# A change to a kernel

A Trainium2 kernel in raw Bass. Each change is traced through the code before it is run; then its result is given, and at the end why.

## The inputs

From the reference program:

~~~python
kernel_name = 'mk_early_fusion_d1_tok_img768_r4_ad33c6'
~~~

The reference program's inputs, by name, type and shape:

~~~text
x: float32 [4, 3, 64, 64]
txt: float32 [4, 128, 192]
L0_tok_W0: float32 [64, 48]
L0_tok_b0: float32 [64]
L0_tok_W1: float32 [64, 192]
L0_tok_b1: float32 [64]
L0_tok_W2: float32 [64, 768]
L0_tok_b2: float32 [64]
L0_tok_Wf: float32 [192, 192]
L0_tok_bf: float32 [192]
L0_tok_idx0: int32 [4096]
L0_tok_idx1: int32 [1024]
L0_tok_idx2: int32 [256]
L0_attn_in_proj_w: float32 [384, 192]
L0_attn_conv_w: float32 [192, 1, 4]
L0_attn_conv_b: float32 [192]
L0_attn_dt_w: float32 [192, 192]
L0_attn_dt_b: float32 [192]
L0_attn_B_w: float32 [16, 192]
L0_attn_C_w: float32 [16, 192]
L0_attn_A_log: float32 [192, 16]
L0_attn_D_param: float32 [192]
L0_attn_out_w: float32 [192, 192]
L0_attn_ln_g: float32 [192]
L0_attn_ln_b: float32 [192]
L0_ffn_Wr: float32 [8, 192]
L0_ffn_Wi: float32 [8, 768, 192]
L0_ffn_bi: float32 [8, 768]
L0_ffn_Wo: float32 [8, 192, 768]
L0_ffn_bo: float32 [8, 192]
~~~

## The kernel

This version passes the check below. Parts that the changes do not touch are left out, as marked.

~~~python
from contextlib import ExitStack
import concourse.bass as bass
import numpy as np
from concourse import mybir
F32 = mybir.dt.float32
BF16 = mybir.dt.bfloat16
I32 = mybir.dt.int32
U32 = mybir.dt.uint32
ALU = mybir.AluOpType
ACT = mybir.ActivationFunctionType
AX_X = mybir.AxisListType.X
P = 128
NB = 4
C = 192
CB = C - P
NJ = 3
L = NJ * P
NT = NJ * NB
# ... lines 19 to 21 left out
N_IMG = 256
G0, G1, G2 = 32, 8, 2
S = 16
K = 4
U = 2 * L
E = 8
F = 768
FC = F // P
FH = F // 2
W_UA, W_UB, W_BI = 0, F, F + FH
W_DN = W_BI + FC
W_E = W_DN + FC * C + 2
# ... lines 34 to 39 left out
TOPK = 2
CW = C + CB
XW = CW + TOPK
# ... lines 43 to 49 stand in the diff
HALF = (P - 1) / 2
LOG1P_SCALE = 0.0051261021233726485
LOG1P_PAIRS = [(-2.32946677, 0.4346165), (-0.08503787, 3.2738333), (-1.43055841, 2.7158022), (1.00917879, 1.1116931)]
C_ID = 0
C_ROW = C_ID + P
C_NEG = C_ROW + 2 * S
C_E8 = C_NEG + 2
# ... lines 57 to 64 stand in the diff
T_HI = T_LO + P * TOPK * NT
T_TOK = T_HI + MT * TOPK * NT
T_UP = T_TOK + TOPK * NT
T_ONE = T_UP + P
N_TAB = T_ONE + P
H_W, H_CB, H_DTB, H_D, H_A = 0, 4, 5, 6, 7
N_CH = H_A + S
def constants():
    c = np.zeros((P, N_CST + N_TAB // 2), np.float32)
    c[:, C_ID:C_ID + P] = np.eye(P)
# ... lines 75 to 78 left out
        c[64 * pair + S:64 * pair + 3 * S, C_NEG] = -1
        c[64 * pair + 2 * S:64 * pair + 3 * S, C_NEG + 1] = -1
    c[:, C_E8:C_E8 + E] = np.arange(E)
# ... lines 82 to 88 stand in the diff
    return c
def routing_table():
    t = np.zeros((P, N_TAB), np.float32)
    t[:, T_LO:T_HI] = np.repeat(np.arange(P) - HALF, TOPK * NT)
    t[:, T_HI:T_TOK] = P * np.repeat(np.arange(MT), TOPK * NT)
    j, b = np.divmod(np.arange(NT), NB)
    t[:, T_TOK:T_UP] = np.tile(NJ * b + j + 1, TOPK)
    t[:, T_UP:T_ONE] = np.triu(np.ones((P, P)), 1)
    t[:, T_ONE:] = 1
    return (t.view(np.uint32) >> 16).astype(np.uint16).view(np.float32)
def interpolation(n_in, copies):
    pos = np.clip((np.arange(N_IMG) + 0.5) * (n_in / N_IMG) - 0.5, 0, n_in - 1)
# ... lines 101 to 109 left out
def build(nc, d, out):
    with ExitStack() as ctx:
        def sb(name, shape, dt=F32):
            return ctx.enter_context(nc.sbuf_tensor(name, shape, dt))
        def sem(name):
            return ctx.enter_context(nc.semaphore(name))
        cst = sb("cst", [P, N_CST])
# ... lines 117 to 136 left out
        bo = sb("bo", [P, C])
        w_all = sb("w_all", [P, E * W_E])
        h_tok = sb("h_tok", [P, NJ, NB, C])
        xn = sb("xn", [P, NJ, NB, C + E])
        x_cm = sb("x_cm", [P, NT * XF])
        u_cm = sb("u_cm", [P, 6 * L])
        z_cm = sb("z_cm", [P, 6 * L])
        dt_cm = sb("dt_cm", [P, 6 * L])
        dtu_cm = sb("dtu_cm", [P, 6 * L])
# ... lines 146 to 165 left out
        ends = sb("ends", [P, 1 + E])
# ... lines 167 to 169 left out
        tok_in = sb("tok_in", [P, MT], I32)
        tok_row = sb("tok_row", [P, MT], I32)
        texi = sb("texi", [1, MT], I32)
# ... lines 173 to 216 left out
        below, all_ones = tab[:, T_UP:T_ONE], tab[:, T_ONE:N_TAB]
        tables = decay[:, :, :].rearrange("p a c -> p (a c)")
        used = 0
        def table(parts, *dims):
            nonlocal used
            size = int(np.prod(dims))
            t = tables[0:parts, used:used + size]
            used += size
            if len(dims) == 1:
                return t
            names = "abc"[:len(dims)]
            return t.rearrange(f"p ({' '.join(names)}) -> p {' '.join(names)}", **dict(zip(names, dims)))
        idf = table(P, NT, TOPK)
# ... lines 230 to 246 stand in the diff
        xf = x_cm[:, 0:NT * XF].rearrange("p (t c) -> p t c", t=NT)
# ... lines 248 to 254 stand in the diff
        ps = ctx.enter_context(nc.psum_tensor("ps", [P, 8, 512], F32))
        def q3(t):
            return t.rearrange("p (q n) -> p q n", q=6)
# ... lines 258 to 265 stand in the diff
        ld_tok = sem("ld_tok")
        ld_in = sem("ld_in")
        ld_mix = sem("ld_mix")
# ... lines 269 to 344 left out
        shift_rdy = sem("shift_rdy")
        top_step = sem("top_step")
        route = sem("route")
# ... lines 348 to 353 stand in the diff
        h_final = sem("h_final")
        x_sent = sem("x_sent")
        xin_l = [sem(f"xin_l{q}") for q in range(NX)]
        xe_ps = sem("xe_ps")
        xe_rdy = sem("xe_rdy")
        up_rdy = sem("up_weights")
        dn_rdy = sem("down_weights")
        up_ps = sem("up_ps")
        hid_rdy = sem("hid_rdy")
# ... lines 363 to 370 stand in the diff
        NORMS = [(0, 2), (0, 0), (0, 1), (1, 0), (2, 0), (1, 1), (2, 1), (1, 2), (2, 2)]
        WARM = {"input weights": 10, "coarse levels": 2, "fine patches": 2, "patches": 7, "normed rows": 7, "convolution": 2,
                "first step": 10, "last rows": 11, "slots": 20, "bias rows": 1, "first tile": 4}
        STEPS = NJ * S
# ... lines 375 to 420 left out
        def expert_loop(eng, step):
            for i in range(NX):
                step(i, i)
            with eng.Fori(1, (MT - 2) // NX) as m:
                for q in range(NX):
                    step(m * NX + q, q)
            for i in range(NX * ((MT - 2) // NX), MT):
                step(i, i % NX)
        def is_at_least(i, n):
            return not isinstance(i, int) or i >= n
        def is_below(i, n):
            return not isinstance(i, int) or i < n
        ROUTE_CNT = 4
# ... lines 434 to 442 stand in the diff
            sp.dma_start(h_tok[:, 2, :, :], d["txt"].rearrange("b p c -> p b c")).then_inc(h_ready, 16)
            sp.dma_start(cst[:, :], d["cst"][:, 0:N_CST]).then_inc(ld_cst, 16)
            sp.dma_start(ip_a[:, :], d["ip_a"]).then_inc(ld_in, 16)
            for half in range(2):
                sp.dma_start(ip_b[CB * half:CB * half + CB, :], d["ip_b"]).then_inc(ld_in, 16)
            for dst, src in ((chan[:, :, :], d["chan"]), (w1T, d["w1T"]), (w2T, d["w2T"]), (w0T, d["w0T"]),
                             (b12[:, :], d["b12"]), (b0[:, :], d["b0"]), (wf_hi, d["wf_hi"]), (wf_lo, d["wf_lo"]),
                             (i12[0:64, :], d["i1"][0:64, 0:N_IMG]), (i12[64:80, :], d["i2"][0:16, 0:N_IMG])):
                sp.dma_start(dst, src).then_inc(ld_tok, 16)
            sp.dma_start(dw[:, :, :], d["dw"]).then_inc(ld_tok, 16)
            for dst, src in ((bc[:, :, 0:3 * S], d["bc"][:, :, 0, 0:3 * S]), (bc[:, :, 3 * S:4 * S], d["bc"][:, :, 1, 0:S]),
                             (ow[:, :, 0:C], d["ow"]), (wr[:, :, :], d["wr"]), (bo[:, :], d["bo"])):
                sp.dma_start(dst, src).then_inc(ld_mix, 16)
            by_channel = d["ln_gb"].rearrange("o g c -> c o g")
            for k in range(2):
                sp.dma_start(gb_c[:, 0, k:k + 1], by_channel[0:P, :, k]).then_inc(ld_mix, 16)
                for half in range(2):
                    sp.dma_start(gb_c[CB * half:CB * half + CB, 1, k:k + 1], by_channel[P:C, :, k]).then_inc(ld_mix, 16)
            sp.dma_start(ln_gb[:, :, :], d["ln_gb"].to_broadcast([P, 2, C])).then_inc(ld_mix, 16)
            def store_bc(n):
                sp.wait_ge(bc_copied, n + 1)
# ... lines 464 to 471 left out
            def broadcast_row(dst, row, signal):
                sp.dma_start(dst[:, 0:4 * P], bc_dram[row:row + 1, :].to_broadcast([P, 4 * P])).then_inc(signal, 16)
# ... lines 474 to 477 left out
            def broadcast_c(at):
                r = at % RING
                if at >= RING:
                    sp.wait_ge(hc_rdy, at - RING + 1)
                broadcast_row(c_sb[r], 2 * S * (at // S) + S + at % S, c_ready[r])
            def broadcast_b(at):
                if at >= 6:
                    sp.wait_ge(pool_driven, pool_drives(at - 6))
                broadcast_row(b_wide_sb, 2 * S * (at // S) + at % S, b_ready)
            def load_expert(e, piece, pieces):
                w = W_E // pieces
# ... lines 489 to 500 stand in the diff
            sp.wait_ge(bc_stored, 16 * 4)
            for at in range(RING):
                broadcast_c(at)
            broadcast_b(5)
            loaded = 0
            for at in range(RING, STEPS):
# ... lines 507 to 509 left out
                if at == S - 2:
                    sp.wait_ge(bc_stored, 16 * 8)
# ... lines 512 to 515 left out
                if at == S:
                    sp.wait_ge(xt_ready, 6)
                    sp.wait_ge(dtu_rdy, 3)
                if at == 2 * S + 7:
                    sp.wait_ge(summed, 2 * S + 1)
                    sp.dma_start(u_cm[:, 0:N_TAB // 2], d["cst"][:, N_CST:N_CST + N_TAB // 2]).then_inc(ld_tab, 16)
# ... lines 522 to 524 left out
            assert loaded == len(loads)
            sp.wait_ge(summed, STEPS)
            for e in range(E - LATE, E - 1):
                load_expert(e, 0, 1)
            send_rows(2)
            sp.wait_ge(route, ROUTE_GATES)
            for j in range(NJ):
# ... lines 532 to 543 stand in the diff
            def gather(dst, table, col, signal):
                pool.indirect_dma_start(dst, None, d[table], bass.IndirectOffsetOnAxis(
                    ap=gidx[:, col:col + 1].bitcast(U32), axis=0)).then_inc(signal, 16)
# ... lines 547 to 553 left out
            def add_shift(n):
                pool.wait_ge(xn_ready, n + 1)
                nc.gpsimd.tensor_tensor(h_tok[:, JS[n], :, :], h_tok[:, JS[n], :, :],
                                        ln_gb[:, 1:2, :].to_broadcast([P, NB, C]), ALU.add).then_inc(hb_rdy, 1)
# ... lines 558 to 578 left out
            for at in range(STEPS - 1):
# ... lines 580 to 586 left out
                nc.gpsimd.tensor_tensor(segments(hcs[at % 2]), inner(states[at % 2]), segments(c_sb[at % RING]),
                                        ALU.mult).then_inc(hc_rdy, 1)
# ... lines 589 to 595 stand in the diff
            def refill(i):
                pool.wait_ge(xe_ps, i - NX + 1)
                pool.wait_ge(gate_rdy, i - NX + 1)
# ... lines 599 to 616 stand in the diff
            def coarse_transposes():
                pe.wait_ge(rearr, 1)
# ... lines 619 to 637 left out
            def token_rows(n, bank, at):
                for i in range(2):
                    o = ps[:, bank, at + 4 * E * i:at + 4 * E * i + 4 * E]
                    for half in range(2):
                        b = 2 * half + i
                        nc.tensor.matmul(o[:, 2 * E * half:2 * E * half + 2 * E], xt_a[:, P * b:P * b + P], w_rt[:, 0, :],
                                         start=(half == 0), stop=False, skip_group_check=True)
                    mm = nc.tensor.matmul(o, xt_b[:, P * i:P * i + P], w_two[:, :, :].rearrange("p h e -> p (h e)"),
                                          start=False, stop=True, skip_group_check=True)
                mm.then_inc(rows_ps, 1)
# ... lines 648 to 763 left out
            def two(o):
# ... lines 765 to 794 left out
            def keep_warm(n, bank):
                for _ in range(n):
                    nc.tensor.matmul(ps[:, bank, 0:256], ident, cst[:, 0:256], start=True, stop=True)
# ... lines 798 to 856 left out
            def sum_states(at):
# ... lines 858 to 861 left out
                nc.tensor.matmul(sums[:, 0:4 * P], ident, hcs[at % 2][:, 0:4 * P], start=False, stop=at % S == S - 1,
                                 skip_group_check=True)
# ... lines 864 to 886 left out
            def out_projection(j, i):
                if i == 0:
                    pe.wait_ge(y_step, j + 1)
                for b in (i, 2 + i):
                    nc.tensor.matmul(attn_rows(j, b), y3[:, b, P * j:P * j + P], ow[:, 0, :], start=False, stop=False,
                                     skip_group_check=True)
# ... lines 893 to 898 left out
            def filler(n=1, bank=7):
                for _ in range(n):
                    nc.tensor.matmul(ps[:, bank, 256:512], ident, cst[:, 0:256], start=False, stop=True,
                                     skip_group_check=True)
# ... lines 903 to 964 left out
            pe.wait_ge(route, ROUTE_CNT)
            rank = ps[:, 6, 0:E * (NT + 1)]
            nc.tensor.matmul(rank, all_ones, run, start=True, stop=False, skip_group_check=True)
            nc.tensor.matmul(rank.rearrange("p (e t) -> p e t", e=E)[:, :, 0:NT], below, cnt[:, :, 1:NT + 1],
                             start=False, stop=True, skip_group_check=True).then_inc(cnt_ps, 1)
            keep_warm(WARM["slots"], 7)
            for k in (1, 0):
                pe.wait_ge(route, ROUTE_LO[1 - k])
                for t in range(NT * k, NT * k + NT):
                    mm = nc.tensor.matmul(ps[:, 7, 0:(2 + k) * MT].rearrange("p (w m) -> p w m", m=MT), at_lo[:, :, t],
# ... lines 975 to 981 stand in the diff
            mm.then_inc(gt_ps, 1)
            pe.wait_ge(gt_rdy, 1)
            keep_warm(WARM["bias rows"], 6)
            for b in range(NB):
                for j in range(2):
                    mm = nc.tensor.matmul(ps[:, b, 256 * j:256 * j + C], gate_t[32 * b:32 * b + E, P * j:P * j + P],
                                          bo[32 * b:32 * b + E, :], start=True, stop=True)
                mm.then_inc(bo_ps, 1)
            for b in range(NB):
                if b >= 2:
                    pe.wait_ge(bo_ps, NB + b - 1)
                nc.tensor.matmul(ps[:, 4 + b % 2, 256 * (b // 2):256 * (b // 2) + C],
                                 gate_t[32 * b:32 * b + E, 2 * P:3 * P], bo[32 * b:32 * b + E, :],
                                 start=True, stop=True).then_inc(bo_ps, 1)
            keep_warm(WARM["first tile"], 6)
            def x_transposed(i, q):
                p = q % 2
                pe.wait_ge(xin_l[q], 16 * (i // NX + 1) if isinstance(i, int) else (i - q) * (16 // NX) + 16)
                if is_at_least(i, 2):
                    pe.wait_ge(xe_rdy, i - 1)
                for c in range(2):
                    mm = nc.tensor.transpose(ps[:, p, P * c:P * c + P], x_in[:, q, P * c:P * c + P], ident)
                mm.then_inc(xe_ps, 1)
            def up_ready(i):
# ... lines 1006 to 1012 stand in the diff
                    mm = nc.tensor.matmul(ps[:, 2 + 2 * p + f // 3, P * (f % 3):P * (f % 3) + P],
                                          w[:, W_UA + P * f:W_UA + P * f + P], xe[:, p, 0:P],
                                          start=first and f % 3 == 0, stop=not first, skip_group_check=True)
                return mm
            def up_high(i, p, first):
                w = w_now[p]
                for f in range(FC // 2):
                    for half in range(2):
                        r = slice(CB * half, CB * half + CB)
                        mm = nc.tensor.matmul(ps[:, 2 + 2 * p + half, P * f:P * f + P],
                                              w[r, W_UB + P * f:W_UB + P * f + P], xe[r, p, P:2 * P],
# ... lines 1024 to 1034 stand in the diff
            pe.wait_ge(h_final, 1)
            x_transposed(0, 0)
            pe.wait_ge(h_final, NB)
            up_ready(0)
# ... lines 1039 to 1060 stand in the diff
        @block.scalar
        def _(act):
            def coarse_order():
                act.wait_ge(gath12, 16 * (G2 + G1))
                nc.scalar.activation(r1.rearrange("p (b d c) -> p d b c", b=NB, d=G1),
                                     g1.rearrange("p d (b c) -> p d b c", b=NB), ACT.Copy).then_inc(rearr, 1)
            def load_table(func):
                nc.scalar.activation(warm_act[:, :], cst[:, C_EPS:C_EPS + 1], func)
# ... lines 1069 to 1078 left out
            def coarse_levels():
                act.wait_ge(ld_tok, 16 * N_TOK)
                act.wait_ge(coarse_ps, 3)
                nc.scalar.activation(y12t[0:64, :], ps[0:EMB, 0, 0:256], ACT.Identity, bias=b12[0:64, 0:1]).then_inc(coarse_sb, 1)
                nc.scalar.activation(y12t[64:128, 0:64], ps[EMB:2 * EMB, 1, 0:64], ACT.Identity, bias=b12[64:128, 0:1]).then_inc(coarse_sb, 1)
# ... lines 1084 to 1088 left out
            def out_weights_transposed():
                act.wait_ge(owt_ps, 1)
                nc.scalar.activation(owt_a, ps[:, 7, 0:C], ACT.Copy)
                nc.scalar.activation(owt_b, ps[0:CB, 7, 256:256 + C], ACT.Copy).then_inc(owt_rdy, 1)
            def token_rows(n, bank, at):
                act.wait_ge(rows_ps, n + 1)
                o = ps[:, bank, at:at + 2 * E * NB].rearrange("p (i h e) -> p h i e", i=2, h=2)
                nc.scalar.activation(p1[:, NB * JS[n]:NB * JS[n] + NB, :].rearrange("p (h i) e -> p h i e", h=2),
                                     o[:, :, :, 0:E], ACT.Copy)
                nc.scalar.activation(xn[:, JS[n], :, C:C + E].rearrange("p (h i) e -> p h i e", h=2), o[:, :, :, E:2 * E],
                                     ACT.Copy).then_inc(rows_rdy, 1)
# ... lines 1100 to 1108 left out
            def patch_order(jt):
                act.wait_ge(gath0[jt], 16 * GROUP)
                nc.scalar.activation(
                    r0[:, 192 * jt:192 * jt + 192].rearrange("p (b k c) -> p k b c", b=NB, k=GROUP),
                    g0[:, GROUP * jt:GROUP * jt + GROUP, :].rearrange("p k (b c) -> p k b c", b=NB),
                    ACT.Copy).then_inc(rearr, 1)
            def patches_transposed(jt):
                act.wait_ge(patch_ps, jt + 1)
                nc.scalar.activation(t0[:, 512 * jt:512 * jt + 512], ps[0:48, patch_bank(jt)[0], :], ACT.Copy).then_inc(patch_sb, 1)
            def fine_level(jt):
# ... lines 1119 to 1121 left out
                nc.scalar.activation(ycat_lo[0:EMB, :], ps[0:EMB, patch_bank(jt)[1], :], ACT.Identity,
                                     bias=b0[:, 0:1]).then_inc(fine_sb, 1)
# ... lines 1124 to 1161 left out
            def convolved_part(n, g):
                act.wait_ge(conv_step, 8 * n + K * (g + 1))
                nc.scalar.activation(run_of(u3, n)[g], run_of(y3, n)[g], ACT.Silu,
                                     bias=chan[:, g, H_CB:H_CB + 1]).then_inc(u_ready, 1)
# ... lines 1166 to 1168 left out
            def absolute(n, g):
                act.wait_ge(dt_ps, 2 * n + g + 1)
                nc.scalar.activation(run_of(dt3, n)[g], dt_bank(n)[g], ACT.Abs,
                                     bias=chan[:, g, H_DTB:H_DTB + 1]).then_inc(abs_rdy, 1)
            def linear(n, g):
                nc.scalar.activation(run_of(dtu3, n)[g], dt_bank(n)[g], ACT.Relu,
                                     bias=chan[:, g, H_DTB:H_DTB + 1]).then_inc(linear_rdy, 1)
# ... lines 1176 to 1185 left out
            def squares_of(n, start=0, stop=len(LOG1P_PAIRS)):
# ... lines 1187 to 1189 left out
                for i in range(start, stop):
                    nc.scalar.activation(packed(squares[i], n, 6), dt3[:, :, RUNS[n][0]:RUNS[n][1]], ACT.Square,
                                         bias=cst[:, C_LOG + i:C_LOG + i + 1]).then_inc(square_rdy, 1)
# ... lines 1193 to 1216 left out
            for g in range(2):
                ins = nc.scalar.activation(diag[:, g, :], ident, ACT.Copy, scale=chan[:, g, H_D:H_D + 1])
# ... lines 1219 to 1272 left out
            def router_rows(j):
                act.wait_ge(shift_rdy, j + 1)
                for t in range(NB * j, NB * j + NB):
                    ins = nc.scalar.activation(xf[:, t, 0:C], h_tok[:, j, t - NB * j, :], ACT.Identity,
                                               bias=shift[:, t:t + 1], scale=rstd[:, 2, t:t + 1])
# ... lines 1278 to 1335 left out
            act.wait_ge(route, ROUTE_EXP)
# ... lines 1337 to 1340 left out
            nc.scalar.activation(gate_t, ps[:, 6, 0:NJ * P], ACT.Copy).then_inc(gt_rdy, 1)
            def hidden(i, p):
                act.wait_ge(up_ps, i + 1)
                if is_at_least(i, 2):
                    act.wait_ge(down_ps, i - 1)
                for f in range(FC):
# ... lines 1347 to 1364 stand in the diff
            v = nc.vector
            dve.wait_ge(ld_cst, 16)
            v.memset(ones_p, 1.0).then_inc(ones_set, 1)
            v.memset(ycat_lo[EMB:EMB + 1, :], 1.0).then_inc(dve_set, 1)
            v.memset(x3[:, :, 0:K - 1], 0.0).then_inc(dve_set, 1)
            def scan_constants():
                rows = cst[:, C_ROW:C_ROW + 2 * S].rearrange("p (u s) -> p u s", u=2)
                v.tensor_copy(pick[:, 0:2, :, :].rearrange("p u s c -> p (u s) c"),
                              cst[:, C_ROW:C_ROW + 2 * S].rearrange("p (n o) -> p n o", o=1)
                              .to_broadcast([P, 2 * S, P])).then_inc(dve_set, 1)
# ... lines 1375 to 1379 left out
                for r in range(RING):
                    ins = v.memset(segments(decay[:, r, :])[:, :, 0:2], 0.0)
                ins.then_inc(dve_set, 1)
            groups = 0
            inverses = 0
            def means(src, first=0):
                nonlocal groups
                norm, j = NORMS[groups]
                for b in range(first, NB):
                    ins = v.bn_stats(stats[:, b, :], src[b])
                ins.then_inc(ln_step, 1)
                groups += 1
                dve.wait_ge(ln_step, groups - groups // (3 + 2 * NJ - 1))
                for b in range(NB):
                    ins = v.bn_aggr(mv[:, norm, NB * j + b, :], stats[:, b, :])
                ins.then_inc(mean_rdy, 1)
# ... lines 1396 to 1406 left out
            def router_weights():
# ... lines 1408 to 1415 left out
                v.tensor_tensor(w_rt[:, :, E:2 * E], w_rt[:, :, 0:E], wide_e(gb_c[:, :, 0]), ALU.mult).then_inc(w_rt_step, 1)
                v.tensor_tensor(w_b[:, :, :], w_rt[:, :, 0:E], wide_e(gb_c[:, :, 1]), ALU.mult).then_inc(w_rt_step, 1)
                v.memset(w_two[:, :, :], 0.0).then_inc(w_rt_step, 1)
                dve.wait_ge(w_rt_step, 4)
                for half in range(2):
                    rows = slice(CB * half, CB * half + CB)
                    v.tensor_copy(w_two[rows, half, :], w_rt[rows, 1, :]).then_inc(w_rt_step, 1)
            def input_scores():
                dve.wait_ge(rows_rdy, NJ)
                v.tensor_tensor(p1[:, :, :], p1[:, :, :], std[:, 0, :].rearrange("p (t o) -> p t o", o=1)
                                .to_broadcast([P, NT, E]), ALU.mult).then_inc(p1_step, 1)
# ... lines 1427 to 1429 left out
            def input_means(n):
                if n == 1:
                    dve.wait_ge(fused_ps, 1)
                    o = patch_bank(0)[2]
                    rows = [ps[:, o + b // 2, C * (b % 2):C * (b % 2) + C] for b in range(NB)]
                    for b in range(2):
                        ins = v.bn_stats(stats[:, b, :], rows[b])
# ... lines 1437 to 1445 left out
            def input_norm(n):
                j = JS[n]
                inverse()
                for b in range(NB):
                    ins = normalise(0, xn[:, j, b, 0:C], h_tok[:, j, b, :], NB * j + b)
# ... lines 1451 to 1467 left out
            def split(n):
                lo, hi = RUNS[n]
                part = b_parts[:, :, lo:hi]
                rows, low = packed(bc_rows, n, 2), packed(rest, n, 2)
# ... lines 1472 to 1555 left out
            def residual(j):
                dve.wait_ge(attn_ps, j + 1)
                means([attn_rows(j, b)[:, 0:C] for b in range(NB)])
                for b in range(NB):
                    ins = normed_rows(j, b)
# ... lines 1561 to 1574 left out
            def new_h(j):
                for b in range(NB):
                    t = NB * j + b
                    ins = v.scalar_tensor_tensor(h_tok[:, j, b, :], rr(b), rstd[:, 1, t:t + 1], h_tok[:, j, b, :],
# ... lines 1579 to 1587 left out
            def largest(j):
                for t in range(NB * j, NB * j + NB):
                    ins = v.max(top_v[:, t, :], logit[:, t, :])
                ins.then_inc(top_step, 1)
                dve.wait_ge(top_step, 2 * j + 1)
            def its_experts(j):
                for t in range(NB * j, NB * j + NB):
                    ins = v.max_index(top_i[:, t, :], top_v[:, t, :], logit[:, t, :])
# ... lines 1596 to 1602 left out
            for at in range(STEPS):
# ... lines 1604 to 1617 left out
                else:
# ... lines 1619 to 1622 left out
                    elif s == 8:
                        if n == 1:
                            dve.wait_ge(hb_rdy, NJ)
# ... lines 1626 to 1637 left out
            v.memset(cnt[:, :, 0:1], 0.0).then_inc(dve_set, 1)
            v.memset(ends[:, 0:1], -HALF).then_inc(dve_set, 1)
            dve.wait_ge(attn_ps, NJ)
            for b in (0, 2):
                ins = v.bn_stats(stats[:, b, :], attn_rows(2, b)[:, 0:C])
            ins.then_inc(half_step, 1)
            dve.wait_ge(half_step, 1)
            for b in (0, 2):
                ins = v.bn_aggr(mv[:, 1, 2 * NB + b, :], stats[:, b, :])
            ins.then_inc(half_step, 1)
            dve.wait_ge(half_step, 2)
            for b in (0, 2):
                ins = normed_rows(2, b)
            ins.then_inc(rr_rdy, 1)
            v.memset(gate_e8, 0.0).then_inc(dve_set, 1)
            dve.wait_ge(attn_ps, NJ + 1)
            for b in (1, 3):
                ins = v.bn_stats(stats[:, b, :], attn_rows(2, b)[:, 0:C])
            ins.then_inc(half_step, 1)
            dve.wait_ge(half_step, 3)
            for b in (1, 3):
                ins = v.bn_aggr(mv[:, 1, 2 * NB + b, :], stats[:, b, :])
            ins.then_inc(mean_rdy, 1)
# ... lines 1661 to 1667 left out
            at_r = 0
            def rt(ins):
                nonlocal at_r
                at_r += 1
                ins.then_inc(route, 1)
                dve.wait_ge(route, at_r)
            def over_e(a):
                return a.rearrange("p (t o) -> p t o", o=1).to_broadcast([P, NT, E])
            dve.wait_ge(top_step, 2 * NJ)
            rt(v.tensor_copy(idf[:, :, :], top_i[:, :, 0:TOPK]))
            e8 = cst[:, C_E8:C_E8 + E].rearrange("p (k t e) -> p k t e", k=1, t=1).to_broadcast([P, TOPK, NT, E])
# ... lines 1679 to 1685 stand in the diff
            for b in (1, 3):
                ins = normed_rows(2, b)
            ins.then_inc(rr_rdy, 1)
            dve.wait_ge(rr_rdy, NJ + 1)
            new_h(2)
            rt(v.tensor_tensor(gtmp[:, 1, :], top_v[:, :, 1], top_v[:, :, 0], ALU.subtract))
            dve.wait_ge(cnt_ps, 1)
            rank = ps[:, 6, 0:E * (NT + 1)].rearrange("p (e t) -> p e t", e=E)
            total = rank[:, :, NT]
# ... lines 1695 to 1702 stand in the diff
            rt(v.tensor_tensor(pos_k[:, :, :, :], hot[:, :, :, :],
                               pos[:, :, :].rearrange("p (o t) e -> p o t e", o=1).to_broadcast([P, TOPK, NT, E]), ALU.mult))
            rt(v.tensor_reduce(slot_f, pos_k[:, :, :, :].rearrange("p k t e -> p (k t) e"), AX_X, ALU.add))
            rt(v.tensor_scalar(slot_hi, slot_f, TO_TILE, -TO_TILE, ALU.add, ALU.add))
            rt(v.tensor_tensor(slot_lo, slot_f, slot_hi, ALU.subtract))
            gate_0 = xf[:, :, C]
            dve.wait_ge(gate_e, 1)
            rt(v.tensor_scalar(gtmp[:, 1, :], gtmp[:, 0, :], 1.0, None, ALU.add))
            rt(v.reciprocal(gate_0, gtmp[:, 1, :]))
            rt(v.tensor_tensor(gate_1[:, :], gtmp[:, 0, :], gate_0, ALU.mult))
            rt(v.tensor_tensor(xf[:, :, C + 1], gate_1[:, :], gate_0, ALU.subtract))
            assert at_r == ROUTE_GATES, at_r
            dve.wait_ge(ld_tab, 16)
            rt(v.tensor_tensor(what[:, 2, :, :], slot_hi.rearrange("p (o t) -> p o t", o=1)
                               .to_broadcast([P, MT, TOPK * NT]), iota_hi, ALU.is_equal))
            v.tensor_scalar(what[:, 0, :, :], what[:, 2, :, :], cst[:, C_P:C_P + 1], None, ALU.mult).then_inc(route, 1)
            v.tensor_tensor(what[:, 1, :, :], what[:, 2, :, :], tile_no.to_broadcast([P, MT, TOPK * NT]), ALU.mult)\
                .then_inc(route, 1)
            at_r += 2
            for k in (1, 0):
                half = slice(NT * k, NT * k + NT)
                at_r += 1
# ... lines 1725 to 1752 stand in the diff
                if is_at_least(i, 2):
                    dve.wait_ge(down_ps, i - 1)
                v.tensor_copy(w_now[p][:, W_DN:W_E], w_all[:, bass.ds(e * W_E + W_DN, W_E - W_DN)]).then_inc(dn_rdy, 1)
            def tokens(i, p):
                dve.wait_ge(xe_ps, i + 1)
                if is_at_least(i, 2):
                    dve.wait_ge(up_ps, i - 1)
                v.tensor_copy(xe[:, p, :], ps[:, p, 0:2 * P]).then_inc(xe_rdy, 1)
            def gates(i, q):
# ... lines 1762 to 1792 stand in the diff
    import concourse.bacc as _bacc
    from concourse import mybir as _mybir
# ... lines 1795 to 1801 left out
    def chunks(w):
        return _np.stack([w[0:128], cat([w[128:192], w[128:192]])], axis=1)
# ... lines 1804 to 1844 left out
~~~

## The check

Each version is built for the chip and then run in the instruction-level simulator with its race detector on. The run must end, and the outputs must be finite and agree with the reference within bounds. A version can fail by a data race, a semaphore race, a deadlock, NaN or inf, wrong values, a read of memory that it has not written, or a refusal by the build. The simulator fills memory that was never written with NaN and refuses most reads of bytes that still belong to an earlier tile.

## Change 1, to the kernel above

~~~diff
--- before.py
+++ after.py
@@ -43,7 +43,6 @@
 XF = C + TOPK
 NTOK = NB * L
 NX = 4
-AHEAD = 6
 MT = (TOPK * NTOK + E * (P - 1)) // P
 EPS = 1e-5
 TO_TILE = 1.5 * 2.0 ** 30
@@ -57,8 +56,8 @@
 C_MASK = C_E8 + E
 C_TILE = C_MASK + E * (NT + 1)
 C_P = C_TILE + MT
-C_PAD = C_P + 1
-C_EPS = C_PAD + 1
+C_ORD = C_P + 1
+C_EPS = C_ORD + NT
 C_LOG = C_EPS + 1
 N_CST = C_LOG + len(LOG1P_PAIRS)
 T_LO = 0
@@ -82,7 +81,7 @@
     c[:, C_MASK:C_MASK + E * (NT + 1)] = (np.arange(E * (NT + 1)) % (NT + 1) != 0)
     c[:, C_TILE:C_TILE + MT] = P * np.arange(MT) - HALF
     c[:, C_P] = np.arange(P)
-    c[:, C_PAD] = P + NTOK + np.arange(P)
+    c[:, C_ORD:C_ORD + NT] = P * np.arange(NT) + np.arange(P)[:, None]
     c[:, C_EPS] = EPS
     c[:, C_LOG:N_CST] = [a for a, _ in LOG1P_PAIRS]
     c[:, N_CST:] = routing_table()
@@ -230,17 +229,22 @@
         found = table(P, 3, MT)
         row_1 = table(P, MT)
         pad_at = table(P, MT)
+        free_sum = table(P, E)
+        free_step = table(P, E)
+        free_0 = table(P, 1)
+        free_at = table(P, MT)
         hot = table(P, TOPK, NT, E)
         pos = table(P, NT, E)
         pos_k = table(P, TOPK, NT, E)
         slot_f = table(P, TOPK * NT)
-        tcmp = table(1, MT, E)
-        tex = table(1, MT)
+        tcmp = table(P, MT, E)
+        tex = table(P, MT)
         small = b_parts[:, :, :].rearrange("p a n -> p (a n)")
         cnt = small[:, 0:E * (NT + 1)].rearrange("p (e t) -> p e t", e=E)
         run = small[:, E * (NT + 1):2 * E * (NT + 1)]
         slot_lo = small[:, 256:256 + TOPK * NT]
         slot_hi = small[:, 320:320 + TOPK * NT]
+        all_before = small[:, 384:384 + E * NT].rearrange("p (e t) -> p e t", e=E)
         flat = pick[:, :, :, :].rearrange("p u s c -> p (u s c)")
         at_lo = flat[:, 0:P * TOPK * NT].rearrange("p (s t) -> p s t", s=P)
         what = flat[:, P * TOPK * NT:(P + 3 * MT) * TOPK * NT].rearrange("p (w m t) -> p w m t", w=3, m=MT)
@@ -248,7 +252,7 @@
         x_in = dt_cm[:, 0:NX * XW].rearrange("p (n c) -> p n c", n=NX)
         xe = u_cm[:, 512:1024].rearrange("p (n c) -> p n c", n=2)
         hid = [u_cm[:, 1024:1792], z_cm[:, 0:F]]
-        y_out = u_cm[:, 1792:1792 + 2 * C].rearrange("p (n c) -> p n c", n=2)
+        y_out = dtu_cm[:, 0:NX * C].rearrange("p (n c) -> p n c", n=NX)
         w_now = [x_cm[:, 0:W_E], y_cm[:, 0:W_E]]
         gate_e8 = z_cm[:, 1536:1920].rearrange("p (t e) -> p t e", t=NT)
         gate_t = z_cm[:, 1920:2304]
@@ -258,8 +262,8 @@
         u3, z3, dt3, dtu3, y3 = (q3(t[:, 0:6 * L]) for t in (u_cm, z_cm, dt_cm, dtu_cm, y_cm))
         x3 = q3(x_cm[:, 0:6 * (L + K - 1)])
         ident = cst[:, C_ID:C_ID + P]
-        x_dram = nc.dram_tensor("x_dram", [NTOK, XW], F32, kind="Internal").ap()
-        sum_dram = nc.dram_tensor("sum_dram", [NTOK + P, C], F32, kind="Internal").ap()
+        x_dram = nc.dram_tensor("x_dram", [1 + NTOK, XW], F32, kind="Internal").ap()
+        out_rows = out.rearrange("b l c -> (b l) c")
         bc_dram = nc.dram_tensor("bc_dram", [NJ * 2 * S, NB * P], F32, kind="Internal").ap()
         ld_idx = sem("ld_idx")
         ld_cst = sem("ld_cst")
@@ -348,6 +352,7 @@
         gate_e = sem("gate_e")
         cnt_ps = sem("cnt_ps")
         tok_ps = sem("tok_ps")
+        free_ps = sem("free_ps")
         gt_ps = sem("gt_ps")
         gt_rdy = sem("gt_rdy")
         bo_ps = sem("bo_ps")
@@ -363,8 +368,7 @@
         down_ps = sem("down_ps")
         y_rdy = sem("y_rdy")
         y_sent = sem("y_sent")
-        sum_set = sem("sum_set")
-        out_st = sem("out_st")
+        h_sent = sem("h_sent")
         N_TOK, N_IN, N_MIX = 11, 3, 12
         JS = [2, 0, 1]
         RUNS = [(2 * P + K - 1, L), (0, P), (P, 2 * P + K - 1)]
@@ -434,9 +438,9 @@
         ROUTE_EXP = 10
         ROUTE_GATES = 18
         ROUTE_LO = (22, 23)
-        ROUTE_E8 = 25
-        ROUTE_TOKENS = 28
-        ROUTE_SCALES = 30
+        ROUTE_BEFORE = 24
+        ROUTE_E8 = 26
+        ROUTE_TOKENS = 31
         @block.sync
         def _(sp):
             sp.dma_start(gidx[:, :], d["gidx"]).then_inc(ld_idx, 16)
@@ -489,12 +493,14 @@
                 at = W_E * e + w * piece
                 sp.dma_start(w_all[:, at:at + w], d["w_all"][:, at:at + w]).then_inc(ld_exp, 16)
             def x_rows(j, c0, c1):
-                return x_dram.rearrange("(b j p) c -> j p b c", b=NB, j=NJ)[j, :, :, c0:c1]
+                return x_dram[1:1 + NTOK, :].rearrange("(p b j) c -> j p b c", b=NB, j=NJ)[j, :, :, c0:c1]
             def send_rows(j):
                 sp.wait_ge(xf_rdy, j + 1)
                 sp.dma_start(x_rows(j, 0, C), xf[:, NB * j:NB * j + NB, 0:C]).then_inc(x_sent, 16)
             def send_gates(j):
                 sp.dma_start(x_rows(j, C, XW), xf[:, NB * j:NB * j + NB, P:XF]).then_inc(x_sent, 16)
+            sp.dma_start(x_dram[0:1, 0:C], d["bo"][E:E + 1, :]).then_inc(x_sent, 16)
+            sp.dma_start(x_dram[0:1, C:XW], d["bo"][E + 1:E + 2, 0:XW - C]).then_inc(x_sent, 16)
             loads = [(e, p) for e in (*range(E - LATE), E - 1) for p in range(PIECES)]
             store_bc(0)
             store_bc(1)
@@ -532,12 +538,10 @@
                 send_gates(j)
             sp.wait_ge(h_final, NB + 2)
             for j in range(NJ):
-                sp.dma_start(sum_dram[0:NTOK, :].rearrange("(b j p) c -> j p b c", b=NB, j=NJ)[j], h_tok[:, j, :, :])\
-                    .then_inc(sum_set, 16)
+                sp.dma_start(out_rows.rearrange("(b j p) c -> j p b c", b=NB, j=NJ)[j], h_tok[:, j, :, :])\
+                    .then_inc(h_sent, 16)
+            sp.wait_ge(h_sent, 16 * NJ)
             sp.wait_ge(y_sent, 16 * MT)
-            for b in range(NB):
-                sp.dma_start(out[b], sum_dram[L * b:L * b + L, :]).then_inc(out_st, 16)
-            sp.wait_ge(out_st, 16 * NB)
         @block.gpsimd
         def _(pool):
             pool.wait_ge(ld_idx, 16)
@@ -589,7 +593,7 @@
                 if by_pool(at + RING):
                     pool_drive(at + RING)
             pool.wait_ge(route, ROUTE_TOKENS)
-            pool.wait_ge(x_sent, 16 * 2 * NJ)
+            pool.wait_ge(x_sent, 16 * (2 * NJ + 2))
             def fetch(i):
                 pool.indirect_dma_start(x_in[:, i % NX, :], None, x_dram, bass.IndirectOffsetOnAxis(
                     ap=tok_in[:, i:i + 1].bitcast(U32), axis=0)).then_inc(xin_l[i % NX], 16)
@@ -599,18 +603,16 @@
                 fetch(i)
             for i in range(NX):
                 fetch(i)
-            for i in range(NX, AHEAD):
-                refill(i)
             for i in range(MT):
-                if i + AHEAD < MT:
-                    refill(i + AHEAD)
+                if i + NX < MT:
+                    refill(i + NX)
                 pool.wait_ge(y_rdy, i + 1)
                 if i:
                     pool.wait_ge(y_sent, 16 * i)
                 else:
-                    pool.wait_ge(sum_set, 16 * NJ)
-                pool.indirect_dma_start(sum_dram, bass.IndirectOffsetOnAxis(
-                    ap=tok_row[:, i:i + 1].bitcast(U32), axis=0), y_out[:, i % 2, :], None,
+                    pool.wait_ge(h_sent, 16 * NJ)
+                pool.indirect_dma_start(out_rows, bass.IndirectOffsetOnAxis(
+                    ap=tok_row[:, i:i + 1].bitcast(U32), axis=0), y_out[:, i % NX, :], None,
                     compute_op=ALU.add).then_inc(y_sent, 16)
         @block.tensor
         def _(pe):
@@ -975,7 +977,9 @@
                                           what[:, 0:2 + k, :, t], start=(t == NT), stop=(t == NT - 1),
                                           skip_group_check=True)
             mm.then_inc(tok_ps, 1)
-            pe.wait_ge(route, ROUTE_E8)
+            pe.wait_ge(route, ROUTE_BEFORE)
+            nc.tensor.matmul(ps[:, 6, NJ * P:NJ * P + E * NT], all_ones, all_before.rearrange("p e t -> p (e t)"),
+                             start=True, stop=True, skip_group_check=True).then_inc(free_ps, 1)
             for j in range(NJ):
                 mm = nc.tensor.transpose(ps[:, 6, P * j:P * j + P],
                                          gate_e8[:, NB * j:NB * j + NB, :].rearrange("p t e -> p (t e)"), ident)
@@ -1006,7 +1010,7 @@
                 pe.wait_ge(xe_rdy, i + 1)
                 pe.wait_ge(up_rdy, i + 1)
                 if is_at_least(i, 2):
-                    pe.wait_ge(hid_rdy, i - 1)
+                    pe.wait_ge(hid_rdy, 2 * i - 2)
             def up_low(i, p, first):
                 w = w_now[p]
                 for f in range(FC):
@@ -1024,11 +1028,13 @@
                                               start=first and f == 0, stop=not first, skip_group_check=True)
                 return mm
             def down(i, p):
-                pe.wait_ge(hid_rdy, i + 1)
+                pe.wait_ge(hid_rdy, 2 * i + 1)
                 pe.wait_ge(dn_rdy, i + 1)
                 if is_at_least(i, 2):
                     pe.wait_ge(y_rdy, i - 1)
                 for f in range(FC):
+                    if f == FC // 2:
+                        pe.wait_ge(hid_rdy, 2 * i + 2)
                     mm = nc.tensor.matmul(ps[:, 6 + p, 0:C], hid[p][:, P * f:P * f + P],
                                           w_now[p][:, W_DN + C * f:W_DN + C * f + C], start=(f == 0), stop=(f == FC - 1))
                 mm.then_inc(down_ps, 1)
@@ -1039,22 +1045,21 @@
             up_low(0, 0, True)
             x_transposed(1, 1)
             up_high(0, 0, False).then_inc(up_ps, 1)
-            x_transposed(2, 2)
             pe.wait_ge(h_final, NB + 2)
             def expert_tile(i, q):
                 if q % 2 == 0:
                     if is_below(i, MT - 2):
                         up_ready(i + 1)
                         up_low(i + 1, 1, True)
+                        x_transposed(i + 2, (q + 2) % NX)
+                    down(i, 0)
+                    if is_below(i, MT - 2):
                         up_high(i + 1, 1, False).then_inc(up_ps, 1)
                         up_ready(i + 2)
                         up_high(i + 2, 0, True)
                         up_low(i + 2, 0, False).then_inc(up_ps, 1)
                     if is_below(i, MT - 3):
                         x_transposed(i + 3, (q + 3) % NX)
-                    down(i, 0)
-                    if is_below(i, MT - 4):
-                        x_transposed(i + 4, q)
                 else:
                     down(i, 1)
             expert_loop(pe, expert_tile)
@@ -1347,18 +1352,22 @@
                     ins = nc.scalar.activation(hid[p][:, P * f:P * f + P],
                                                ps[:, 2 + 2 * p + f // 3, P * (f % 3):P * (f % 3) + P],
                                                ACT.Gelu, bias=w_now[p][:, W_BI + f:W_BI + f + 1])
-                ins.then_inc(hid_rdy, 1)
+                    if f % (FC // 2) == FC // 2 - 1:
+                        ins.then_inc(hid_rdy, 1)
             hidden(0, 0)
             def expert_tile(i, q):
                 p = q % 2
-                if is_below(i, MT - 1):
-                    hidden(i + 1, 1 - p)
                 act.wait_ge(down_ps, i + 1)
-                if is_at_least(i, 2):
-                    act.wait_ge(y_sent, 16 * (i - 1))
+                if is_at_least(i, NX):
+                    act.wait_ge(y_sent, 16 * (i - NX + 1))
                 act.wait_ge(gate_rdy, i + 1)
-                nc.scalar.activation(y_out[:, p, :], ps[:, 6 + p, 0:C], ACT.Copy,
+                nc.scalar.activation(y_out[:, q, :], ps[:, 6 + p, 0:C], ACT.Copy,
                                      scale=gate_q[:, bass.ds(i, 1)]).then_inc(y_rdy, 1)
+                if p == 0:
+                    if is_below(i, MT - 1):
+                        hidden(i + 1, 1)
+                    if is_below(i, MT - 2):
+                        hidden(i + 2, 0)
             expert_loop(act, expert_tile)
         @block.vector
         def _(dve):
@@ -1679,7 +1688,8 @@
             rt(v.tensor_tensor(hot[:, :, :, :], idf[:, :, :].rearrange("p t (k o) -> p k t o", o=1)
                                .to_broadcast([P, TOPK, NT, E]), e8, ALU.is_equal))
             dve.wait_ge(dve_set, 10)
-            rt(v.tensor_tensor(cnt[:, :, 1:NT + 1].rearrange("p e t -> p t e"), hot[:, 0, :, :], hot[:, 1, :, :], ALU.add))
+            one, two = (hot[:, k, :, :].rearrange("p (j b) e -> p j b e", j=NJ) for k in range(TOPK))
+            rt(v.tensor_tensor(cnt[:, :, 1:NT + 1].rearrange("p e (b j) -> p j b e", b=NB), one, two, ALU.add))
             rt(v.tensor_tensor_scan(run, cst[:, C_MASK:C_MASK + E * (NT + 1)], cnt[:, :, :].rearrange("p e t -> p (e t)"),
                                     0.0, ALU.mult, ALU.add))
             assert at_r == ROUTE_CNT
@@ -1695,8 +1705,10 @@
             rt(v.tensor_scalar(raised[:, :], total, HALF, TO_TILE, ALU.add, ALU.add))
             rt(v.tensor_scalar(whole[:, :], raised[:, :], -TO_TILE, None, ALU.add))
             rt(v.tensor_tensor_scan(ends[:, 1:1 + E], ones_e[:, :], whole[:, :], -HALF, ALU.mult, ALU.add))
-            rt(v.tensor_tensor(pos[:, :, :], rank[:, :, 0:NT].rearrange("p e t -> p t e"),
-                               ends[:, 0:E].rearrange("p (o e) -> p o e", o=1).to_broadcast([P, NT, E]), ALU.add))
+            rt(v.tensor_tensor(pos[:, :, :].rearrange("p (j b) e -> p j b e", j=NJ),
+                               rank[:, :, 0:NT].rearrange("p e (b j) -> p j b e", b=NB),
+                               ends[:, 0:E].rearrange("p (j b e) -> p j b e", j=1, b=1).to_broadcast([P, NJ, NB, E]),
+                               ALU.add))
             row_shift(2)
             rt(v.tensor_tensor(gtmp[:, 0, :], gtmp[:, 1, :], rstd[:, 2, :], ALU.mult))
             assert at_r == ROUTE_EXP, at_r
@@ -1725,28 +1737,42 @@
                 assert at_r == ROUTE_LO[1 - k], at_r
                 v.tensor_tensor(at_lo[:, :, half], slot_lo[:, half].rearrange("p (o t) -> p o t", o=1)
                                 .to_broadcast([P, P, NT]), iota_lo[:, :, half], ALU.is_equal).then_inc(route, 1)
+            rt(v.tensor_tensor(all_before, rank[:, :, 0:NT], cst[:, C_ORD:C_ORD + NT].rearrange("p (o t) -> p o t", o=1)
+                               .to_broadcast([P, E, NT]), ALU.is_equal))
+            assert at_r == ROUTE_BEFORE, at_r
             v.tensor_tensor(pos_k[:, 0, :, :], hot[:, 0, :, :], gate_0.rearrange("p (t o) -> p t o", o=1)
                             .to_broadcast([P, NT, E]), ALU.mult)
             rt(v.tensor_tensor(pos_k[:, 1, :, :], hot[:, 1, :, :], over_e(gate_1[:, :]), ALU.mult))
             rt(v.tensor_tensor(gate_e8[:, :, 0:E], pos_k[:, 0, :, :], pos_k[:, 1, :, :], ALU.add))
             assert at_r == ROUTE_E8, at_r
-            dve.wait_ge(tok_ps, 1)
-            rt(v.tensor_copy(found[:, :, :], ps[:, 7, 0:3 * MT].rearrange("p (w m) -> p w m", w=3)))
-            rt(v.scalar_tensor_tensor(row_1, found[:, 1, :], float(P), found[:, 0, :], ALU.mult, ALU.add))
-            rt(v.tensor_scalar(tok_in[:, :], row_1, float(-P), 0.0, ALU.add, ALU.max))
-            assert at_r == ROUTE_TOKENS, at_r
-            rt(v.tensor_scalar(pad_at, row_1, 0.0, cst[:, C_PAD:C_PAD + 1], ALU.is_equal, ALU.mult))
-            rt(v.scalar_tensor_tensor(tok_row[:, :], row_1, float(-P), pad_at, ALU.add, ALU.add))
-            assert at_r == ROUTE_SCALES, at_r
-            t31 = cst[0:1, C_TILE:C_TILE + MT].rearrange("p (m o) -> p m o", o=1).to_broadcast([1, MT, E])
-            rt(v.tensor_tensor(tcmp[:, :, :], ends[0:1, 1:1 + E].rearrange("p (o e) -> p o e", o=1).to_broadcast([1, MT, E]),
+            t31 = cst[:, C_TILE:C_TILE + MT].rearrange("p (m o) -> p m o", o=1).to_broadcast([P, MT, E])
+            rt(v.tensor_tensor(tcmp[:, :, :], ends[:, 1:1 + E].rearrange("p (o e) -> p o e", o=1).to_broadcast([P, MT, E]),
                                t31, ALU.is_le))
             rt(v.tensor_reduce(tex[:, :], tcmp[:, :, :], AX_X, ALU.add))
-            rt(v.tensor_scalar(texi[:, :], tex[:, :], float(E - 1), None, ALU.min))
+            rt(v.tensor_scalar(texi[:, :], tex[0:1, :], float(E - 1), None, ALU.min))
+            dve.wait_ge(tok_ps, 1)
+            seat = ps[:, 7, 0:3 * MT].rearrange("p (w m) -> p w m", w=3)
+            rt(v.tensor_copy(found[:, :, :], seat))
+            rt(v.scalar_tensor_tensor(tok_in[:, :], found[:, 0, :], float(NT), found[:, 1, :], ALU.mult, ALU.add))
+            assert at_r == ROUTE_TOKENS, at_r
+            def token_rows():
+                dve.wait_ge(free_ps, 1)
+                rt(v.tensor_reduce(free_sum, ps[:, 6, NJ * P:NJ * P + E * NT].rearrange("p (e t) -> p e t", e=E),
+                                   AX_X, ALU.add))
+                rt(v.tensor_tensor(free_step[:, 0:E - 1], free_sum[:, 1:E], free_sum[:, 0:E - 1], ALU.subtract))
+                rt(v.tensor_scalar(free_0, free_sum[:, 0:1], float(P - 1), None, ALU.add))
+                rt(v.tensor_tensor(tcmp[:, :, 0:E - 1], tcmp[:, :, 0:E - 1],
+                                   free_step[:, 0:E - 1].rearrange("p (o e) -> p o e", o=1).to_broadcast([P, MT, E - 1]),
+                                   ALU.mult))
+                rt(v.tensor_reduce(free_at, tcmp[:, :, 0:E - 1], AX_X, ALU.add))
+                rt(v.tensor_scalar(pad_at, found[:, 1, :], 0.0, None, ALU.is_equal))
+                rt(v.scalar_tensor_tensor(pad_at, free_at, free_0, pad_at, ALU.add, ALU.mult))
+                rt(v.scalar_tensor_tensor(row_1, found[:, 1, :], float(P), found[:, 0, :], ALU.mult, ALU.add))
+                rt(v.scalar_tensor_tensor(tok_row[:, :], row_1, float(-P), pad_at, ALU.add, ALU.add))
             def up_weights(i, p):
                 e = dve.value_load(texi[0:1, bass.ds(i, 1)], min_val=0, max_val=E - 1)
                 if is_at_least(i, 2):
-                    dve.wait_ge(hid_rdy, i - 1)
+                    dve.wait_ge(hid_rdy, 2 * i - 2)
                 v.tensor_copy(w_now[p][:, 0:W_DN], w_all[:, bass.ds(e * W_E, W_DN)]).then_inc(up_rdy, 1)
             def down_weights(i, p):
                 e = dve.value_load(texi[0:1, bass.ds(i, 1)], min_val=0, max_val=E - 1)
@@ -1762,31 +1788,32 @@
                 v.scalar_tensor_tensor(gate_q[:, bass.ds(i, 1)], x_in[:, q, CW + 1:XW], found[:, 2, bass.ds(i, 1)],
                                        x_in[:, q, CW:CW + 1], ALU.mult, ALU.add).then_inc(gate_rdy, 1)
             dve.wait_ge(ld_exp, 16 * (PIECES * (E - LATE + 1) + LATE - 1))
-            dve.wait_ge(x_sent, 16 * 2 * NJ)
+            dve.wait_ge(x_sent, 16 * (2 * NJ + 2))
             up_weights(0, 0)
             for b in range(NB):
                 dve.wait_ge(bo_ps, b + 1)
                 v.tensor_tensor(h_tok[:, 0:2, b, :], h_tok[:, 0:2, b, :],
                                 ps[:, b, :].rearrange("p (j c) -> p j c", j=2)[:, :, 0:C], ALU.add).then_inc(h_final, 1)
+            token_rows()
             tokens(0, 0)
             gates(0, 0)
             dve.wait_ge(bo_ps, 2 * NB)
             for h in range(2):
                 v.tensor_tensor(h_tok[:, 2, 2 * h:2 * h + 2, :], h_tok[:, 2, 2 * h:2 * h + 2, :],
                                 ps[:, 4:6, 256 * h:256 * h + C], ALU.add).then_inc(h_final, 1)
-            def entered(i, q):
-                tokens(i, q % 2)
-                gates(i, q)
-                up_weights(i, q % 2)
-            entered(1, 1)
+            up_weights(1, 1)
+            tokens(1, 1)
+            gates(1, 1)
             down_weights(0, 0)
-            entered(2, 2)
-            down_weights(1, 1)
             def expert_tile(i, q):
-                if is_below(i, MT - 3):
-                    entered(i + 3, (q + 3) % NX)
+                p = q % 2
                 if is_below(i, MT - 2):
-                    down_weights(i + 2, q % 2)
+                    up_weights(i + 2, p)
+                if is_below(i, MT - 1):
+                    down_weights(i + 1, 1 - p)
+                if is_below(i, MT - 2):
+                    tokens(i + 2, p)
+                    gates(i + 2, (q + 2) % NX)
             expert_loop(dve, expert_tile)
 def kernel(**x):
     import numpy as _np
~~~

### Trace

1. Hunks in order.
 - Constants: `AHEAD` goes; `C_PAD` becomes `C_ORD`, NT=12 columns.
 - Tables: `free_*` added, `tcmp`/`tex` widened to P partitions, `all_before` at `small[384:480]`.
 - `y_out` moves to `dtu_cm[:, 0:768]` with 4 slots.
 - DRAM: `x_dram` gains row 0; `sum_dram` goes; adds now land in `out_rows`.
 - Semaphores: `free_ps` and `h_sent` added, `sum_set` and `out_st` removed; route marks become 24, 26, 31.
 - sync: two stores to row 0, `h_tok` stored to `out`.
 - gpsimd: `x_sent` target 16*8, refill distance 4, scatter into `out_rows`.
 - tensor: wait on `ROUTE_BEFORE`, one matmul into bank 6 columns 384:480, then the gate transposes; `hid_rdy` counts two per tile; tile order changed.
 - scalar: half-tile increments, `y_out[:, q]`, `hidden` moved after the output.
 - vector: count order (b j), `all_before`, expert table, `token_rows()`, tile order.

2. Do the route marks agree with the increments? `ROUTE_LO` ends at 23. `all_before` makes 24 = `ROUTE_BEFORE`. The first `pos_k` product has no increment, the second gives 25, and `gate_e8` gives 26 = `ROUTE_E8`. `tcmp`, `tex`, `texi` give 27 to 29, then `found` 30 and `tok_in` 31 = `ROUTE_TOKENS`. The counts match the asserts.

3. Tensor queue around the new matmul. The code is `pe.wait_ge(route, ROUTE_BEFORE)`, a matmul of `all_ones` by `all_before` into `ps[:, 6, 384:480]`, then `nc.tensor.transpose(ps[:, 6, P * j:P * j + P], gate_e8[:, NB * j:NB * j + NB, :]...)`.
 The operand `all_before` is complete at route 24, so the matmul is covered. Is `gate_e8` complete when the transposes read it? Its writer is `rt(v.tensor_tensor(gate_e8[:, :, 0:E], pos_k[:, 0, :, :], pos_k[:, 1, :, :], ALU.add))`, the increment that takes route to 26. The removed line was `pe.wait_ge(route, ROUTE_E8)`. No new wait stands between the matmul and the transposes: the hunk's lines are contiguous there.

4. Could another edge order it? The tensor engine's preceding waits are `ROUTE_LO` values 22 and 23, then 24. After route reaches 24 the vector engine still has three operations to run: two `pos_k` products and the `gate_e8` add. The vector engine does not wait for the tensor engine between 24 and 26; its next such wait is `dve.wait_ge(tok_ps, 1)`, after 26. So neither side waits for the other. The only printed name still using `ROUTE_E8` is the assert on the vector side.
 The Trainium skill's architecture page says engines run in parallel and meet only through semaphores. Thus the transposes' read of `z_cm[:, 1536:1920]` and the vector write of columns 0:E in each of the 12 groups have no order. The earlier `v.memset(gate_e8, 0.0)` means the bytes are written, so this is not an unwritten read; stale zeros would be picked up.

5. Bank 6 use by that matmul. The vector reads of `rank` in bank 6 end with `all_before` at route 24, so the write at 384:480 follows them. The three transposes write 0:384, disjoint from 384:480; nothing accumulates, so cleared written bits do no damage there.

6. Does `token_rows()` read bank 6 safely? It waits `free_ps` 1, then reduces `ps[:, 6, 384:480]`. Before it, the vector engine has waited for `bo_ps` up to 4 only. The tensor engine, past those four, issues the bo products into banks 4 and 5 (waiting only on its own `bo_ps`) and `keep_warm(WARM["first tile"], 6)`, four matmuls into `ps[:, 6, 0:256]`. Its following wait, `h_final` 1, comes after them. So warm writes and the vector read of the same bank have no order either; columns differ, but the skill's PSUM page states that same bank and quadrant collides even at disjoint columns. This is a second fault of the same kind. The first `down` into bank 6 comes after `h_final` NB+2, which the vector engine reaches only after `token_rows`; that one is ordered.

7. New loop, first trips. Tensor: up tile 0 gives `up_ps` 1. Tile 0 step: `up_ready(1)` needs `xe_rdy` 2 and `up_rdy` 2, both from the vector prologue. `x_transposed(2)` needs `xe_rdy` 1. `down(0)` waits `hid_rdy` 1, then 2 at f=3. `up_high(1)` gives `up_ps` 2. `up_ready(2)` needs `hid_rdy` 2, `xe_rdy` 3, `up_rdy` 3; vector step 0 supplies these from `hid_rdy` 2, `xe_ps` 3 and `up_ps` 1. Scalar step 0 waits `down_ps` 1, writes y, then `hidden(1)` and `hidden(2)` need `up_ps` 2, 3 and `down_ps` 1 for tile 2. No cycle appears.

8. Middle and late trips. At i=2 the tensor engine needs x tile 5, whose refill is issued at gpsimd i=1 after `y_rdy` 2 and `y_sent` 16. Scalar output of tile 1 precedes its work on tile 3, so that fetch comes. `refill(i + NX)` stops at MT-1. Near the end `is_below(i, MT - 2)` guards tile i+2 consistently on tensor, scalar and vector. For `y_out` slot q at i=4, the wait is `y_sent` 16, which covers slot 0. `hid` and `w_now` reuse waits are `2 * i - 2`, i.e. both halves of tile i-2.

9. DRAM. Row 0 is written by two stores counted in `x_sent` 16*8, waited in full by gpsimd and vector. The first scatter waits `h_sent` 48, the three `h_tok` stores; later scatters wait `16 * i`. The contents of `d["bo"]` rows E and E+1 are in left-out lines. `h_tok` is complete at `h_final` 6 before sync stores it.

10. Weighing. The unordered read of `gate_e8` is present on every schedule, since no chain of waits joins route 26 to the transposes, and it is met before the expert loop starts. The bank 6 overlap of step 6 comes later. Wrong gate biases would follow, but the race detector should speak first. The forecast is a data race on `gate_e8`.

Verdict before the run: it fails with a data race (chance of passing: 4 in 100).

### Result

The version failed with a data race.

~~~text
RaceCondition: Single-core race (core 0)
WRITE(z_cm) without proper synchronization with prior op READ(z_cm) which is PE instruction #646, but this WRITE is only synchronized with PE instructions through #600.
Prior Instruction I-1854 :  PE Matmult out=[dt.float32@ps_set+3072:[[4096, 128], [1, 128]]] in=[dt.float32@cst_set:[[323, 128], [1, 128]], dt.float32@z_cm_set+1536:[[2304, 128], [1, 128]]] start_tensor_calc=True stop_tensor_calc=True is_transpose=True tile_size=(128, 128) tile_position=(0, 0) 
Current Instruction I-3743 : DVE TensorTensor wait:S[route]>=25 out=[dt.float32@z_cm_set+1536:[[2304, 128], [32, 12], [1, 8]]] in=[dt.float32@decay_set+515:[[2340, 128], [1, 96]], dt.float32@decay_set+611:[[2340, 128], [1, 96]]] op=AluOpType.add  update:S[route]++1
~~~

## Trying a fix

Steps 3 and 4 found this: PE #646, a transpose reading z_cm from 1536, is unordered with the DVE add that waits route 25 and makes 26. A repair must restore the ROUTE_E8 wait after the new matmul. Step 6's bank 6 overlap also needs an order, through route 32.

~~~diff
--- before.py
+++ after.py
@@ -981,4 +981,5 @@
             nc.tensor.matmul(ps[:, 6, NJ * P:NJ * P + E * NT], all_ones, all_before.rearrange("p e t -> p (e t)"),
                              start=True, stop=True, skip_group_check=True).then_inc(free_ps, 1)
+            pe.wait_ge(route, ROUTE_E8)
             for j in range(NJ):
                 mm = nc.tensor.transpose(ps[:, 6, P * j:P * j + P],
@@ -998,4 +999,5 @@
                                  gate_t[32 * b:32 * b + E, 2 * P:3 * P], bo[32 * b:32 * b + E, :],
                                  start=True, stop=True).then_inc(bo_ps, 1)
+            pe.wait_ge(route, ROUTE_TOKENS + 1)
             keep_warm(WARM["first tile"], 6)
             def x_transposed(i, q):
~~~

The transposes now start after route 26, when gate_e8 is complete; the vector engine needs nothing from them to get there. The wait for 32 holds the warm matmuls until the free_sum reduce has left bank 6. That reduce needs free_ps 1 and bo_ps 4, both issued earlier on the tensor queue, so no cycle arises. The remaining risk is a fault that the first race hid, in the reordered expert loop or in left-out lines. Chance of passing: 86 in 100.

The patched version stopped with an error in the simulator.

~~~text
ValueError: indirect scatter repeats destination indices within one instruction (index: positions) {1: [9, 10, 11, 12, 13, 14, 15, 16, 17, 18, 19, 20, 21, 22, 23, 24, 25, 26, 27, 28, 29, 30, 31, 32, 33, 34, 35, 36, 37, 38, 39, 40, 41, 42, 43, 44, 45, 46, 47, 48, 49, 50, 51, 52, 53, 54, 55, 56, 57, 58, 59, 60, 61, 62, 63, 64, 65, 66, 67, 68, 69, 70, 71, 72, 73, 74, 75, 76, 77, 78, 79, 80, 81, 82, 83, 84, 85, 86, 87, 88, 89, 90, 91, 92, 93, 94, 95, 96, 97, 98, 99, 100, 101, 102, 103, 104, 105, 106, 107, 108, 109, 110, 111, 112, 113, 114, 115, 116, 117, 118, 119, 120, 121, 122, 123, 124, 125, 126, 127]} with compute_op=add: trn2 combines the initial value with ONE of those positions' data, not all of them; destination indices must be unique within an indirect DMA
~~~

### A second try, on top of the first

The first fault is gone; one that it hid now shows. A scatter names row 1 at positions 9 to 127. `rank` equals `C_ORD` for each token in the leading run of expert e and for the next one, so the `all_ones` sum is that run plus 1 on every partition. `free_0` adds 127 and `tok_row` subtracts 128, so all pads get one row. The `free_0` and `C_ORD` lines replaced the distinct `C_PAD` rows. Pads need distinct rows that the tile does not use. Partition p can take P * t + p, with t its own first token outside the expert, counted from `run`. If all 12 are inside, t = 0 serves an expert of more than 128 tokens, whose later tiles hold only rows from 128 up. No sum across partitions is then needed, so the matmul and both bank 6 orders go.

~~~diff
--- before.py
+++ after.py
@@ -82,5 +82,5 @@
     c[:, C_TILE:C_TILE + MT] = P * np.arange(MT) - HALF
     c[:, C_P] = np.arange(P)
-    c[:, C_ORD:C_ORD + NT] = P * np.arange(NT) + np.arange(P)[:, None]
+    c[:, C_ORD:C_ORD + NT] = 1 + np.arange(NT)
     c[:, C_EPS] = EPS
     c[:, C_LOG:N_CST] = [a for a, _ in LOG1P_PAIRS]
@@ -353,5 +353,4 @@
         cnt_ps = sem("cnt_ps")
         tok_ps = sem("tok_ps")
-        free_ps = sem("free_ps")
         gt_ps = sem("gt_ps")
         gt_rdy = sem("gt_rdy")
@@ -978,7 +977,4 @@
                                           skip_group_check=True)
             mm.then_inc(tok_ps, 1)
-            pe.wait_ge(route, ROUTE_BEFORE)
-            nc.tensor.matmul(ps[:, 6, NJ * P:NJ * P + E * NT], all_ones, all_before.rearrange("p e t -> p (e t)"),
-                             start=True, stop=True, skip_group_check=True).then_inc(free_ps, 1)
             pe.wait_ge(route, ROUTE_E8)
             for j in range(NJ):
@@ -999,5 +995,4 @@
                                  gate_t[32 * b:32 * b + E, 2 * P:3 * P], bo[32 * b:32 * b + E, :],
                                  start=True, stop=True).then_inc(bo_ps, 1)
-            pe.wait_ge(route, ROUTE_TOKENS + 1)
             keep_warm(WARM["first tile"], 6)
             def x_transposed(i, q):
@@ -1740,5 +1735,6 @@
                 v.tensor_tensor(at_lo[:, :, half], slot_lo[:, half].rearrange("p (o t) -> p o t", o=1)
                                 .to_broadcast([P, P, NT]), iota_lo[:, :, half], ALU.is_equal).then_inc(route, 1)
-            rt(v.tensor_tensor(all_before, rank[:, :, 0:NT], cst[:, C_ORD:C_ORD + NT].rearrange("p (o t) -> p o t", o=1)
+            rt(v.tensor_tensor(all_before, run.rearrange("p (e t) -> p e t", e=E)[:, :, 1:NT + 1],
+                               cst[:, C_ORD:C_ORD + NT].rearrange("p (o t) -> p o t", o=1)
                                .to_broadcast([P, E, NT]), ALU.is_equal))
             assert at_r == ROUTE_BEFORE, at_r
@@ -1759,9 +1755,9 @@
             assert at_r == ROUTE_TOKENS, at_r
             def token_rows():
-                dve.wait_ge(free_ps, 1)
-                rt(v.tensor_reduce(free_sum, ps[:, 6, NJ * P:NJ * P + E * NT].rearrange("p (e t) -> p e t", e=E),
-                                   AX_X, ALU.add))
+                rt(v.tensor_reduce(free_sum, all_before, AX_X, ALU.add))
+                rt(v.tensor_scalar(free_step, free_sum, float(NT), float(-NTOK), ALU.is_equal, ALU.mult))
+                rt(v.scalar_tensor_tensor(free_sum, free_sum, float(P), free_step, ALU.mult, ALU.add))
                 rt(v.tensor_tensor(free_step[:, 0:E - 1], free_sum[:, 1:E], free_sum[:, 0:E - 1], ALU.subtract))
-                rt(v.tensor_scalar(free_0, free_sum[:, 0:1], float(P - 1), None, ALU.add))
+                rt(v.tensor_scalar(free_0, free_sum[:, 0:1], float(P), cst[:, C_P:C_P + 1], ALU.add, ALU.add))
                 rt(v.tensor_tensor(tcmp[:, :, 0:E - 1], tcmp[:, :, 0:E - 1],
                                    free_step[:, 0:E - 1].rearrange("p (o e) -> p o e", o=1).to_broadcast([P, MT, E - 1]),
~~~

Pads now differ by partition, and each row lies outside the tile's expert, so no index repeats. One case stays open: an expert of fewer than 128 tokens that holds all 12 of one partition, which is most unlikely. Route marks up to 31 stay as they were, and the transposes keep their wait for 26. The remaining risk is a refusal of the reshaped operands, or wrong values that the scatter error hid. Chance of passing: 80 in 100.

The patched version passed the check.

The run confirms that the order on `gate_e8` and distinct pad rows suffice for this check; the patched version was not run on a chip. It cures both faults and gives up the `free_ps` matmul and its row search across partitions. The forecast's "each row lies outside the tile's expert" is false: in the t = 0 fallback, row p is that expert's own, outside this tile only. The open case of fewer than 128 tokens still needs mending.

## Why change 1 failed

The rule behind the race is the one that step 4 names: engines run in parallel and only semaphores order them. Before the change, `pe.wait_ge(route, ROUTE_E8)` protected the transposes. A chip could be harmed too, because stale gates could enter the bias rows; not run.

The scatter had a second fault, with its own rule. The Trainium skill's DMA page says that destination indices must be unique within one indirect DMA; with accumulate-add a repeated row gets one addend and not the sum. Before the change, `C_PAD` held `P + NTOK + np.arange(P)`, so each pad had its own row in the spare part of `sum_dram`. `out_rows` has no spare rows, so in the scatters as this kernel issues them the pads must share the real ones without meeting each other or a token of their tile. Order between DMAs, such as the `y_sent` waits give, does not help inside one DMA. If the pads' addends are zero, which likely rests on left-out rows of `d["bo"]`, a chip would lose nothing by the repeats.

The trace in hindsight. The forecast was right, and steps 3 and 4 decided it.

Step 8 has two false statements. "after `y_rdy` 2 and `y_sent` 16" is wrong: at i=1 `refill(i + NX)` stands before those waits, so `refill(5)` follows `y_rdy` 1 and `h_sent` 48, plus its own `xe_ps` 2 and `gate_rdy` 2. "`hid` and `w_now` reuse waits are `2 * i - 2`" is wrong for `hid`, where `hidden` waits for `down_ps` at `i - 1`, and for the down part of `w_now`, where `down_weights` waits for `down_ps` at `i - 1` too; it holds for the part that `up_weights` writes.

Step 6's second fault, warm matmuls in bank 6 beside the `free_sum` read, is real in the code, but no message shows it. The patched version lacks it, because `free_sum` no longer reads PSUM. The passing run found no deadlock in the new loop. Step 9 checked the order of the scatters but not whether the rows within one of them differ, and so missed the repeated pad row; it also left the contents of `d["bo"]` open.

To carry over. When a wait is replaced by an earlier one on the same semaphore to serve an inserted instruction, check that every later instruction on that engine is still ordered, by this wait or another, after the count at which its own operands are complete. When a scatter loses its spare rows, also check that its indices stay distinct within each DMA, pads included.
